# A change to a kernel

A Trainium2 kernel in raw Bass. Each change is traced through the code before it is run; then its result is given, and at the end why.

## The inputs

From the reference program:

~~~python
kernel_name = 'mk_early_fusion_d1_tok_img1024_r4_4831ce'
~~~

The reference program's inputs, by name, type and shape:

~~~text
x: float32 [16, 3, 96, 96]
txt: float32 [16, 32, 256]
L0_tok_cls_token: float32 [1, 1, 256]
L0_tok_cls_pos_embedding: float32 [1, 1, 256]
L0_tok_ln1_g: float32 [768]
L0_tok_ln1_b: float32 [768]
L0_tok_W: float32 [768, 256]
L0_tok_bias: float32 [256]
L0_tok_ln2_g: float32 [256]
L0_tok_ln2_b: float32 [256]
L0_attn_wq: float32 [256, 256]
L0_attn_wk: float32 [256, 256]
L0_attn_wv: float32 [256, 256]
L0_ffn_shared_up: float32 [1, 256, 1024]
L0_ffn_shared_down: float32 [1, 1024, 256]
L0_ffn_routed_up: float32 [8, 256, 1024]
L0_ffn_routed_down: float32 [8, 1024, 256]
L0_ffn_router_w: float32 [256, 8]
~~~

## The kernel

This version passes the check below. Parts that the changes do not touch are left out, as marked.

~~~python
from contextlib import ExitStack
import concourse.bass as bass
from concourse import mybir
F32 = mybir.dt.float32
F32R = mybir.dt.float32r
I32 = mybir.dt.int32
U32 = mybir.dt.uint32
ALU = mybir.AluOpType
ACT = mybir.ActivationFunctionType
AX = mybir.AxisListType
P = 128
NB, NPATCH, NTXT, D, F, NE = 16, 36, 32, 256, 1024, 8
SEQ = 1 + NPATCH + NTXT
T = NB * SEQ
PATCH = 768
# ... lines 16 to 26 stand in the diff
GT = GB * SEQ
QSCALE = 1.0 / 16.0
NT = -(-T // P)
TPAD = NT * P
ROWS = [min(P, T - P * i) for i in range(NT)]
LAG = 3
SG = 3
NSG = NT // SG
SN = SG * P
TILES = (2 * T - 1) // P + NE
CAP = -(-T // P)
RING = 4
HB = 5
EW = 2 * KD * F
UPW = KD * F
NX = NE + 1
# ... lines 43 to 49 left out
def fusion_layer(nc, patches, txt, cls_token, cls_pos, ln1_gb, tok_w, tok_bias, ln2_g, ln2_b,
                 wq, wk, wv, w_up, w_dn, router_w, c_mats, c_small, c_pe, c_rope, out):
# ... lines 52 to 54 left out
    def sb(name, shape, dt=F32, where=ctx, side="left"):
        return where.enter_context(nc.sbuf_tensor(name, shape, dt, side=side))
    def sem(name):
        return ctx.enter_context(nc.semaphore(name))
    xn_d = nc.dram_tensor("normalized_tokens", [T + P, D], F32).ap()
    base_d = nc.dram_tensor("residual_tokens", [T, D], F32).ap()
    with ctx:
# ... lines 62 to 94 left out
        hT = sb("hT", [P, 2, 2, KD, GT], F32R, where=turning)
        turning.close()
        xgT = sb("xgT", [P, 2, 2, KD, P], F32R)
        hg = sb("hg", [P, 2, F])
        xg = sb("xg", [P, 2, D])
        before_y = ExitStack()
        hn2 = sb("hn2", [SEQ, 2, GB, D], where=before_y)
        rout = sb("rout", [P, 8, NT * NE], where=before_y)
        rpick = sb("rpick", [P, 2, NT * NE], where=before_y)
        rsel = sb("rsel", [P, (NT + 1) * NE], where=before_y)
        rcmp = sb("rcmp", [P, NE * CAP], where=before_y)
        zero = sb("zero", [P, D], where=before_y)
        sb("gap2", [P, 152], where=before_y)
        base = sb("base", [P, NT, D], where=before_y)
        before_y.close()
        xy_all = sb("xy_all", [P, TILES, D])
# ... lines 111 to 123 stand in the diff
        rope = sb("rope", [P, 2, SEQ], where=slots12)
        ast = sb("ast", [SEQ, NG, GB, 6], where=slots12)
        amv = sb("amv", [SEQ, NG, GB, 2], where=slots12)
        ars = sb("ars", [SEQ, NG, GB], where=slots12)
        anb = sb("anb", [SEQ, NG, GB], where=slots12)
# ... lines 129 to 136 stand in the diff
        turned = ExitStack()
        lturn = sb("lturn", [NE, TPAD], where=turned)
        turned.close()
        in_lane = sb("in_lane", [P, 2 * NT, P], where=early)
        above = sb("above", [P, 2 * NT, TILES], where=early)
# ... lines 142 to 155 stand in the diff
        early.close()
        ring = sb("ring", [P, RING, 2, EW], F32R)
        hT_n = sb("hT_n", [P, 2, KD, TPAD], F32R, shared, "right")
# ... lines 159 to 165 stand in the diff
        s_pool = sem("pool_chain")
        half_ready = sem("half_ready")
        t_stats, t_rstd, t_shift = sem("t_stats"), sem("t_rstd"), sem("t_shift")
        t_normed, t_tr, t_aff, t_gain = sem("t_normed"), sem("t_tr"), sem("t_aff"), sem("t_gain")
        t_mm, t_stats2, t_rstd2, t_done = sem("t_mm"), sem("t_stats2"), sem("t_rstd2"), sem("t_done")
# ... lines 171 to 177 stand in the diff
        a_scores, a_sub, a_exp, a_pT, a_pTs = (sem(n) for n in ("a_scores", "a_sub", "a_exp", "a_pT", "a_pTs"))
        a_pv, a_h2 = sem("a_pv"), sem("a_h2")
        f_shift = sem("f_shift")
        f_stats, f_rstd, f_normed, f_base, f_tr, f_hi, f_lo = (
            sem(n) for n in ("f_stats", "f_rstd", "f_normed", "f_base", "f_tr", "f_hi", "f_lo"))
        pads, rws_ready, logits = sem("pads"), sem("rws_ready"), sem("logits")
        l_turned, l_taken = sem("l_turned"), sem("l_taken")
        r_sub, r_exp, r_mask, r_prefix, r_tiles = (
            sem(n) for n in ("r_sub", "r_exp", "r_mask", "r_prefix", "r_tiles"))
        r_told, r_table_mm, r_table = sem("r_told"), sem("r_table_mm"), sem("r_table")
        xn_out = [sem(f"xn_out{i}") for i in range(2)]
        base_kept, base_in = sem("base_kept"), [sem(f"base_in{q}") for q in range(NSG)]
        trash_in = sem("trash_in")
        rows_in = [sem(f"rows_in{i}") for i in range(4)]
        p_high = sem("p_high")
        slot_free = sem("slot_free")
        empty_row = sem("empty_row")
        w_in = [sem(f"w_in{i}") for i in range(2)]
        w_free, w_ready = sem("w_free"), sem("w_ready")
        s_up, s_act, s_lo, s_down, s_base = (sem(n) for n in ("s_up", "s_act", "s_lo", "s_down", "s_base"))
        x_in = [sem(f"x_in{i}") for i in range(2)]
        x_tr, x_hi, x_lo = sem("x_tr"), sem("x_hi"), sem("x_lo")
        e_up, e_act, e_tr, e_hi, e_lo = (sem(n) for n in ("e_up", "e_act", "e_tr", "e_hi", "e_lo"))
# ... lines 201 to 206 stand in the diff
        LANES, TABLE, TABLE_AT = 128, 256, 15
        hidden_bank, turned_bank = 2, 0
        up_bank, down_bank = (2, 3), (0, 1, 5)
        block = ctx.enter_context(nc.Block())
        def run_steps(eng, step):
            for s in range(-1, 3):
                step(s, s % 2, first=True, x=s >= 0, tr=s >= 0)
            pairs = (TILES - 2 - 3) // 2
            with eng.Fori(0, pairs) as i:
                for c in range(2):
                    step(2 * i + (3 + c), (3 + c) % 2)
            for s in range(3 + 2 * pairs, TILES + 1):
                step(s, s % 2, x=s + 2 < TILES, up=s + 1 < TILES, tr=s < TILES)
        @block.sync
        def _(sp):
# ... lines 222 to 237 stand in the diff
            for n, w in enumerate((wq, wk)):
                sp.dma_start(wqk[:, n, :, :], w.rearrange("(k p) d -> p k d", p=P)).then_inc(attn_w_in, 16)
            sp.dma_start(wvs[:, :, :], wv.rearrange("(k p) d -> p k d", p=P)).then_inc(attn_w_in, 16)
            sp.dma_start(rope[:, :, :], c_rope).then_inc(rope_in, 16)
            sp.wait_ge(cls_ready, 1)
# ... lines 243 to 255 stand in the diff
            sp.dma_start(xn_d[T:T + P, :], zero[:, :]).then_inc(trash_in, 16)
            def load_base(q):
                i0, i1 = SG * q, min(SG * (q + 1), T // P)
                sp.dma_start(base[:, i0:i1, :], base_d[P * i0:P * i1, :].rearrange("(i p) d -> p i d", p=P)).then_inc(base_in[q], 16)
            def keep_normed(g):
                sp.wait_ge(f_normed, g + 1)
                sp.dma_start(xn_d[GT * g:GT * (g + 1), :].rearrange("(b s) d -> s b d", s=SEQ),
                             hn2[:, g % 2, :, :]).then_inc(xn_out[g % 2], 16)
            def keep_base(g):
                sp.wait_ge(f_base, g + 1)
                sp.dma_start(base_d[GT * g:GT * (g + 1), :].rearrange("(b s) d -> s b d", s=SEQ),
                             h[:, GB * g:GB * (g + 1), :]).then_inc(base_kept, 16)
            for g in range(2):
                keep_normed(g)
                keep_base(g)
            sp.wait_ge(base_kept, 16 * GROUPS_OF[0])
# ... lines 272 to 274 left out
            for g in range(2, NG):
                keep_base(g)
                sp.wait_ge(base_kept, 16 * GROUPS_OF[g - 1])
                load_base(g - 1)
            sp.dma_start(base[0:ROWS[NT - 1], NT - 1, :], base_d[P * (NT - 1):T, :]).then_inc(base_in[NSG - 1], 16)
            def store_base(q):
                i0, i1 = SG * q, min(SG * (q + 1), T // P)
                sp.wait_ge(s_base, SG * (q + 1))
                sp.dma_start(out[P * i0:P * i1, :].rearrange("(i p) d -> p i d", p=P), base[:, i0:i1, :]).then_inc(base_out, 16)
            def place_rows(t):
                sp.wait_ge(rows_in[t % 4], 16 * (t // 4 + 1))
                if t >= 2:
                    sp.wait_ge(x_tr, t - 1)
                sp.dma_start(xg[:, t % 2, :], xy_all[:, t, :]).then_inc(x_in[t % 2], 16)
# ... lines 289 to 293 left out
            sp.dma_start(out[P * (NT - 1):T, :], base[0:ROWS[NT - 1], NT - 1, :]).then_inc(base_out, 16)
            for t in range(2, TILES):
                place_rows(t)
            sp.wait_ge(y_out, 16 * TILES)
        @block.gpsimd
        def _(pool):
# ... lines 300 to 311 left out
            def split(x, part, c0, c1):
                pool.wait_ge(w_in[part], 16 * (x + 1))
                hi, lo = (ring[:, x % RING, v, UPW * part + c0:UPW * part + c1] for v in range(2))
                link(nc.gpsimd.tensor_scalar(hi, stage[:, part, c0:c1], 1.0, 0.0, ALU.mult, ALU.add))
# ... lines 316 to 324 left out
                    pool.wait_ge(ffn_done, 1)
                split(x, part, 0, UPW).then_inc(w_free, 1)
                if part == 1:
                    turn_done(x)
                load_weights(2 * x + part + 2)
            link(nc.gpsimd.memset(half_neg[:, :], -0.5))
            pool.sem_inc(half_ready, 1)
            nc.gpsimd.memset(hT_n[:, :, :, T:TPAD].bitcast(F32), 0.0).then_inc(pads, 1)
            def root(o, i, n, done):
                nc.gpsimd.tensor_tensor(o, i, half_neg[0:n, 0:o.shape[-1]], ALU.pow).then_inc(done, 1)
            def attention_root(g):
                pool.wait_ge(a_stats, g + 1)
                root(ars[:, g, :], amv[:, g, :, 1], SEQ, a_rstd)
            def tok_root(i):
                pool.wait_ge(t_stats, i + 1)
                r = TROWS[i]
# ... lines 341 to 347 stand in the diff
                root(rs2[:, g, :], mv2[:, g, :, 1], SEQ, f_rstd)
            PIECE = UPW // 4
            def piece(x, n):
                part, k = n // 4, n % 4
                last = split(x, part, PIECE * k, PIECE * (k + 1))
                if k == 3:
                    last.then_inc(w_free, 1)
                    if part == 1:
                        turn_done(x)
                    load_weights(2 * x + part + 2)
            tok_root(0)
            tok_root(1)
            pool.wait_ge(cls_in, 32)
# ... lines 361 to 368 stand in the diff
            tok_root2(1)
# ... lines 370 to 383 stand in the diff
            attention_root(3)
            piece(0, 2)
            piece(0, 3)
            flat_root(0)
            piece(0, 4)
            piece(0, 5)
            flat_root(1)
            piece(0, 6)
            piece(0, 7)
            pool.wait_ge(a_v, NG)
            pool.wait_ge(a_rope, NG)
            piece(1, 0)
            piece(1, 1)
            flat_root(2)
            piece(1, 2)
            piece(1, 3)
# ... lines 400 to 409 left out
            def add_rows(t0, t1):
                for t in range(t0, t1):
# ... lines 412 to 415 left out
                    pool.indirect_dma_start(out, bass.IndirectOffsetOnAxis(ap=dest[:, t:t + 1].bitcast(U32), axis=0),
                                            xy_all[:, t, :], None, compute_op=ALU.add).then_inc(y_out, 16)
# ... lines 418 to 443 left out
            add_rows(0, TILES)
        @block.scalar
        def _(act):
            act.dma_start(mats[:, :, :], c_mats).then_inc(first_in, 16)
            act.dma_start(lngb[:, :, :], ln1_gb).then_inc(first_in, 16)
            act.wait_ge(half_ready, 1)
            nc.scalar.activation(warm[:, :], half_neg[:, 0:1], ACT.Identity)
            def tok_norm(i):
                act.wait_ge(t_shift, i + 1)
                r = TROWS[i]
                nc.scalar.activation(xp[0:r, i, :], xp[0:r, i, :], ACT.Identity, bias=tnb[0:r, i:i + 1],
                                     scale=trs[0:r, i:i + 1]).then_inc(t_normed, 1)
            def tok_turned(i):
                act.wait_ge(t_tr, i + 1)
                if i >= 2:
                    act.wait_ge(t_mm, i - 1)
# ... lines 460 to 466 stand in the diff
                act.wait_ge(attn_w_in, 48)
                nc.scalar.activation(wqk2[:, 0, :, :, :], wqk[:, :, :, :], ACT.Copy)
                nc.scalar.activation(wv2[:, 0, :, :], wvs[:, :, :], ACT.Copy).then_inc(a_whi, 1)
            def attention_norm(g):
                act.wait_ge(a_norm_in, g + 1)
                if g >= 1:
                    act.wait_ge(a_tr, g)
                for b in range(GB):
                    last = nc.scalar.activation(hn[:, b, :], h[:, GB * g + b, :], ACT.Identity,
                                                bias=anb[:, g, b:b + 1], scale=ars[:, g, b:b + 1])
                last.then_inc(a_normed, 1)
            def attention_copy(g):
                act.wait_ge(a_tr, g + 1)
                if g >= 2:
                    act.wait_ge(a_v, g - 1)
                nc.scalar.activation(hT[:, g % 2, 0, :, :], ps[:, 0:2, 0:GT], ACT.Copy).then_inc(a_hT, 1)
# ... lines 483 to 505 left out
                    act.wait_ge(f_tr, g - 1)
                    act.wait_ge(xn_out[g % 2], 16)
                for b in range(GB):
                    last = nc.scalar.activation(hn2[:, g % 2, b, :], h[:, GB * g + b, :], ACT.Identity,
                                                bias=nb2[:, g, b:b + 1], scale=rs2[:, g, b:b + 1])
                last.then_inc(f_normed, 1)
            def flat_base(g):
                for b in range(GB):
                    last = nc.scalar.activation(h[:, GB * g + b, :], h[:, GB * g + b, :], ACT.Identity,
                                                bias=nb2[:, g, b:b + 1], scale=sp2[:, g, b:b + 1])
                last.then_inc(f_base, 1)
            def flat_high(g):
                act.wait_ge(f_tr, g + 1)
                for c in range(KD):
                    nc.scalar.activation(hT_n[:, 0, c, GT * g:GT * (g + 1)], flat_ps(g, c), ACT.Copy).then_inc(f_hi, 1)
            tok_norm(0)
# ... lines 522 to 533 stand in the diff
            attention_values(0)
            attention_norm(2)
            for g in range(NG):
                attention_exp(g)
                attention_probs(g)
                if g + 2 < NG:
                    attention_copy(g + 2)
                if g >= 1:
                    flat_norm(g - 1)
                if g + 1 < NG:
                    attention_values(g + 1)
                if 1 <= g < NG - 1:
                    flat_high(g - 1)
                    flat_base(g - 1)
                if g + 3 < NG:
                    attention_norm(g + 3)
# ... lines 550 to 589 left out
            def x_high(s, c, first=False):
                act.wait_ge(x_tr, s + 3)
                if not (first and s < 0):
# ... lines 593 to 595 left out
            for s in (-2, -1):
                x_high(s, s % 2, first=True)
            def step(s, c, first=False, x=True, up=True, tr=True):
                if x:
                    x_high(s, c, first)
                if up:
                    if not (first and s < 1):
# ... lines 603 to 607 left out
                if tr:
                    if not (first and s < 2):
                        act.wait_ge(ffn_done, s)
                    for half in range(2):
                        act.wait_ge(e_tr, 2 * s + (1 + half))
                        nc.scalar.activation(hgT[:, c, 0, 4 * half:4 * half + 4, :],
                                             ps[:, turned_bank + half, :].rearrange("p (k t) -> p k t", k=4),
                                             ACT.Copy).then_inc(e_hi, 1)
            run_steps(act, step)
        @block.tensor
        def _(te):
            def transpose(o, i, n):
                return nc.tensor.transpose(o, i, ident[0:n, 0:n])
            def ring_place(turn):
                return nc.s_assert_within(turn % 4, 0, RING - 1,
                                          skip_runtime_bounds_check_because="eplace is made of a place in the ring")
            def tok_transposes(i):
                te.wait_ge(t_normed, i + 1)
                if i >= 2:
# ... lines 627 to 633 stand in the diff
                te.wait_ge(t_aff, i + 1)
                if i >= 2:
                    te.wait_ge(t_gain, i - 1)
                r = TROWS[i]
                o = ps[0:r, 4 + i % 2, 0:D]
                for c in range(KP):
                    nc.tensor.matmul(o, xT[:, i % 2, c, 0:r], tw[:, c, :], start=c == 0, stop=False)
                nc.tensor.matmul(o, ones[0:1, 0:r], biasr[:, :], start=False, stop=True).then_inc(t_mm, 1)
            def attention_transposes(g):
                te.wait_ge(a_normed, g + 1)
                if g >= 1:
                    te.wait_ge(a_low, g)
                if g >= 3:
                    te.wait_ge(a_h2, g - 2)
                for b in range(GB):
                    for c in range(KD):
                        last = transpose(ps[:, c, SEQ * b:SEQ * (b + 1)], hn[:, b, P * c:P * (c + 1)], SEQ)
                last.then_inc(a_tr, 1)
            def attention_qk(g):
# ... lines 653 to 659 stand in the diff
                    if g >= 3 and eo == 0:
                        te.wait_ge(f_lo, g - 2)
                    for w in range(2):
                        last = split_product(ps[:, 2 + 2 * eo + w, 0:GT],
                                             [([wqk2[:, v, w, c, P * eo:P * (eo + 1)] for v in range(2)],
                                               [hT[:, g % 2, v, c, :] for v in range(2)]) for c in range(KD)])
                last.then_inc(a_qk, 1)
            def attention_v(g):
                if g >= 1:
                    te.wait_ge(a_exp, g)
                    te.wait_ge(a_pTs, g)
                for b in (2, 3, 0, 1):
                    last = split_product(ps[0:SEQ, 6 + b // 2, D * (b % 2):D * (b % 2 + 1)],
                                         [([hT[:, g % 2, v, c, SEQ * b:SEQ * (b + 1)] for v in range(2)],
                                           [wv2[:, v, c, :] for v in range(2)]) for c in range(KD)])
                last.then_inc(a_v, 1)
# ... lines 676 to 709 left out
            def x_transposes(s, c, first=False):
                te.wait_ge(x_in[c], 8 * s + (32 - 8 * c))
                if not (first and s < -1):
# ... lines 713 to 752 left out
                        te.wait_ge(a_h2, NG)
                        te.wait_ge(f_lo, 3)
                    elif f == 0:
                        te.wait_ge(s_base, SG * q)
                    for j in range(SG):
                        a = [hid[:, n % HB, v, P * j:P * (j + 1)] for v in range(2)]
                        b = [ring[:, 0, v, UPW + D * f:UPW + D * (f + 1)] for v in range(2)]
                        for m, (x, y) in enumerate(((0, 0), (0, 1), (1, 0))):
                            last = nc.tensor.matmul(ps[:, down_bank[j], 0:D], a[x], b[y], start=f == 0 and m == 0,
                                                    stop=f == KF - 1 and m == 2)
                    last.then_inc(s_down, 1)
            def shared_steps(n0, n1):
                for n in range(n0, n1):
                    shared_up(n, n + 1)
                    shared_down(n - LAG, n - LAG + 1)
            te.wait_ge(first_in, 32)
# ... lines 769 to 776 stand in the diff
                tok_product(i)
            attention_qk(0)
            attention_transposes(1)
            attention_v(0)
            attention_scores(0)
            for g in range(NG - 1):
                attention_qk(g + 1)
                attention_probs(g)
                if g + 2 < NG:
                    attention_transposes(g + 2)
                attention_v(g + 1)
                attention_out(g)
                if g >= 1:
                    flat_transposes(g - 1)
                attention_scores(g + 1)
            te.wait_ge(w_ready, 4)
# ... lines 793 to 810 left out
            for i in range(NT):
                nc.tensor.matmul(ps[:, 6, NE * (i + 1):NE * (NT + 1)].rearrange("p (n e) -> p n e", e=NE), ones,
                                 rsel[:, NE * i:NE * (i + 1)].unsqueeze(1).to_broadcast([P, NT - i, NE]),
# ... lines 814 to 826 left out
            for n in range(NSG * KF - LAG, NSG * KF):
                shared_down(n, n + 1)
                if n + 1 < NSG * KF:
                    x_transposes(n + 1 - NSG * KF, (n + 1 - NSG * KF) % 2, first=True)
            te.wait_ge(s_down, NSG * KF)
            te.sem_inc(ffn_done, 1)
            def step(s, c, first=False, x=True, up=True, tr=True):
                if x:
                    x_transposes(s, c, first)
                if up:
                    te.wait_ge(x_lo, s + 2)
                    if first and s == -1:
# ... lines 839 to 844 left out
                    for half in range(2):
                        if not (first and s < 0):
# ... lines 847 to 851 left out
                if tr:
                    if first and s == 0:
                        te.wait_ge(s_base, NT)
                    for half in range(2):
                        te.wait_ge(e_act, 2 * s + (1 + half))
                        if not (first and s < 1):
# ... lines 858 to 862 left out
                if not (first and s < 1):
                    te.wait_ge(e_lo, 2 * s)
                    if not (first and s < 2):
# ... lines 866 to 875 left out
        def _(dve):
# ... lines 877 to 881 left out
                dve.wait_ge(s_dve, link_count[0])
            def tok_stats(i):
                dve.wait_ge(patches_in[i], 16)
                r = TROWS[i]
                for j in range(2):
                    last = v.bn_stats(tst[0:r, i, 6 * j:6 * j + 6], xp[0:r, i, 384 * j:384 * (j + 1)])
                link(last)
                link(v.bn_aggr(tmv[0:r, i, :], tst[0:r, i, :]))
                v.tensor_scalar(tmv[0:r, i, 1:2], tmv[0:r, i, 1:2], EPS, None, ALU.add).then_inc(t_stats, 1)
            def tok_shift(i):
                dve.wait_ge(t_rstd, i + 1)
                r = TROWS[i]
                v.scalar_tensor_tensor(out=tnb[0:r, i:i + 1], in0=tmv[0:r, i, 0:1], scalar=-1.0, in1=trs[0:r, i:i + 1],
                                       op0=ALU.mult, op1=ALU.mult).then_inc(t_shift, 1)
            def tok_stats2(i):
                dve.wait_ge(t_mm, i + 1)
# ... lines 898 to 905 stand in the diff
                v.tensor_scalar(tmv[0:r, n, 1:2], tmv[0:r, n, 1:2], EPS, None, ALU.add).then_inc(t_stats2, 1)
                v.scalar_tensor_tensor(out=tt[0:r, i % 3, :], in0=o, scalar=tmv[0:r, n, 0:1], in1=vecs[0:r, 0, :],
                                       op0=ALU.subtract, op1=ALU.mult).then_inc(t_gain, 1)
            def tok_end(i):
                dve.wait_ge(t_rstd2, i + 1)
# ... lines 911 to 923 stand in the diff
                    last = v.bn_stats(ast[:, g, b, :], h[:, GB * g + b, :])
                link(last)
                for b in range(GB):
                    last = v.bn_aggr(amv[:, g, b, :], ast[:, g, b, :])
                link(last)
                v.tensor_scalar(amv[:, g, :, 1], amv[:, g, :, 1], EPS, None, ALU.add).then_inc(a_stats, 1)
            def attention_bias(g):
                dve.wait_ge(a_rstd, g + 1)
                v.scalar_tensor_tensor(out=anb[:, g, :], in0=amv[:, g, :, 0], scalar=-1.0, in1=ars[:, g, :],
                                       op0=ALU.mult, op1=ALU.mult).then_inc(a_norm_in, 1)
            def attention_low(g):
                dve.wait_ge(a_hT, g + 1)
                v.tensor_tensor(hT[:, g % 2, 1, :, :], ps[:, 0:2, 0:GT], hT[:, g % 2, 0, :, :].bitcast(F32),
                                ALU.subtract).then_inc(a_low, 1)
            def attention_weights():
                dve.wait_ge(a_whi, 1)
# ... lines 940 to 951 left out
            def attention_rope(g):
                v.tensor_tensor(qk[:, 0, :, :], qk[:, 0, :, :], ps[:, 4:6, 0:GT], ALU.add)
# ... lines 954 to 962 left out
            def attention_end(g):
                dve.wait_ge(a_pv, g + 1)
                for b in range(GB):
                    last = v.scalar_tensor_tensor(
                        out=h[:, GB * g + b, :], in0=ps[0:SEQ, b // 2, D * (b % 2):D * (b % 2 + 1)],
                        scalar=asm[:, 2, b:b + 1], in1=h[:, GB * g + b, :], op0=ALU.mult, op1=ALU.add)
                last.then_inc(a_h2, 1)
            def flat_stats(g):
# ... lines 971 to 977 left out
                v.tensor_scalar(mv2[:, g, :, 1], mv2[:, g, :, 1], EPS, None, ALU.add).then_inc(f_stats, 1)
            def flat_shift(g):
                dve.wait_ge(f_rstd, g + 1)
                v.tensor_scalar(sp2[:, g, :], rs2[:, g, :], 1.0, None, ALU.add)
                v.scalar_tensor_tensor(out=nb2[:, g, :], in0=mv2[:, g, :, 0], scalar=-1.0, in1=rs2[:, g, :],
                                       op0=ALU.mult, op1=ALU.mult).then_inc(f_shift, 1)
            def flat_low(g):
                cols = slice(GT * g, GT * (g + 1))
                for c in range(KD):
                    dve.wait_ge(f_hi, KD * g + c + 1)
                    last = v.tensor_tensor(hT_n[:, 1, c, cols], flat_ps(g, c), hT_n[:, 0, c, cols].bitcast(F32), ALU.subtract)
                last.then_inc(f_lo, 1)
            tok_stats(0)
            tok_shift(0)
            tok_stats(1)
# ... lines 993 to 1015 stand in the diff
            v.tensor_scalar(token[:, :], small[:, S_TOK:S_TOK + NT], -float(T + P), None, ALU.add)
            dve.wait_ge(router_in, 16)
            link(v.tensor_copy(rws[:, 0, :, :], rw[:, :, :]))
            v.tensor_tensor(rws[:, 1, :, :], rw[:, :, :], rws[:, 0, :, :].bitcast(F32), ALU.subtract).then_inc(rws_ready, 1)
            def shared_parts(n0, n1):
                for n in range(n0, n1):
                    dve.wait_ge(s_act, n + 1)
                    v.tensor_tensor(hid[:, n % HB, 1, :], ps[:, up_bank[n % 2], 0:SN], hid[:, n % HB, 0, :].bitcast(F32),
                                    ALU.subtract).then_inc(s_lo, 1)
            def shared_end(i0, i1):
                for i in range(i0, i1):
                    dve.wait_ge(s_down, KF * (i // SG + 1))
                    dve.wait_ge(base_in[i // SG], 16 * (1 + i // SG // (NSG - 1)))
                    r = ROWS[i]
                    v.tensor_tensor(base[0:r, i, :], base[0:r, i, :], ps[0:r, down_bank[i % SG], 0:D], ALU.add).then_inc(s_base, 1)
# ... lines 1031 to 1066 left out
            over_e = lambda a: a.unsqueeze(2).to_broadcast([P, NT, NE])
            rank = small[:, S_RANK:S_RANK + NE].unsqueeze(1).to_broadcast([P, NT, NE])
# ... lines 1069 to 1073 left out
            link(v.tensor_reduce(rsm[:, 1, :], n3(rout[:, 1, :]), AX.X, ALU.add))
# ... lines 1075 to 1077 left out
            for k in range(2):
# ... lines 1079 to 1085 left out
                if k == 0:
                    link(v.scalar_tensor_tensor(out=rout[:, 3, :], in0=pick, scalar=-2.0, in1=pk,
                                                op0=ALU.mult, op1=ALU.add))
                    shared_parts(7, 8)
            link(v.tensor_tensor(rsel[:, 0:NE * NT], rpick[:, 0, :], rpick[:, 1, :], ALU.add))
# ... lines 1091 to 1098 left out
            v.tensor_scalar(lanes[:, :], ps[:, 6, LANES:LANES + P], -float(P), None, ALU.add)
            c3 = rcmp[:, :].rearrange("p (e k) -> p e k", k=CAP)
            link(v.tensor_tensor(c3, rtab[:, 0, :].unsqueeze(2).to_broadcast([P, NE, CAP]),
                                 small[:, S_THR:S_THR + CAP].unsqueeze(1).to_broadcast([P, NE, CAP]), ALU.is_gt))
            link(v.tensor_reduce(rtab[:, 1, :], c3, AX.X, ALU.add))
            link(v.tensor_tensor_scan(rtab[:, 2, :], small[:, S_ONE:S_ONE + NE], rtab[:, 1, :], 0.0, ALU.mult, ALU.add))
            link(v.tensor_tensor(rtab[:, 3, :], rtab[:, 2, :], rtab[:, 1, :], ALU.subtract))
            link(v.tensor_scalar(rtab[:, 3, :], rtab[:, 3, :], float(P), None, ALU.mult))
            link(v.tensor_tensor(n3(rout[:, 5, :]), n3(ps[:, 6, 0:NE * NT]),
                                 rtab[:, 3, :].unsqueeze(1).to_broadcast([P, NT, NE]), ALU.add))
            shared_parts(10, 11)
            for k in range(2):
                link(v.tensor_tensor(rout[:, 6 + k, :], rout[:, 5, :], rpick[:, k, :], ALU.mult))
                last = v.tensor_reduce(slot[:, NT * k:NT * (k + 1)], n3(rout[:, 6 + k, :]), AX.X, ALU.add)
# ... lines 1113 to 1115 left out
            link(v.tensor_tensor(above[:, :, :], slot[:, :].unsqueeze(2).to_broadcast([P, TO, TILES]),
                                 tile_from[:, :].unsqueeze(1).to_broadcast([P, TO, TILES]), ALU.is_ge))
            link(v.tensor_reduce(turn_count[:, :], above[:, :, :], AX.X, ALU.add))
            link(v.scalar_tensor_tensor(out=lane[:, :], in0=turn_count[:, :], scalar=-float(P), in1=slot[:, :],
                                        op0=ALU.mult, op1=ALU.add))
# ... lines 1121 to 1123 left out
            link(v.tensor_tensor(mark[:, :].rearrange("p (k n) -> p k n", k=2),
                                 token[:, :].unsqueeze(1).to_broadcast([P, 2, NT]),
                                 lane[:, :].rearrange("p (k n) -> p k n", k=2), ALU.subtract))
            v.tensor_tensor(told[:, :, 0, :], in_tile[:, :, :], mark[:, :].unsqueeze(2).to_broadcast([P, TO, TILES]), ALU.mult)
            v.tensor_tensor(told[:, :, 1, :], in_tile[:, :, :],
                            rsm[:, 3:5, :].rearrange("p k n -> p (k n)").unsqueeze(2).to_broadcast([P, TO, TILES]), ALU.mult)
            shared_parts(12, 13)
            v.tensor_tensor(in_lane[:, :, :], lanes[:, :].unsqueeze(1).to_broadcast([P, TO, P]),
                            lane[:, :].unsqueeze(2).to_broadcast([P, TO, P]), ALU.is_equal).then_inc(r_told, 1)
            shared_parts(13, TABLE_AT)
            e3 = ecmp[:, :].rearrange("p (t e) -> p t e", e=NE)
            link(v.tensor_tensor(e3, small[:, S_TILE:S_TILE + TILES].unsqueeze(2).to_broadcast([P, TILES, NE]),
                                 rtab[:, 2, :].unsqueeze(1).to_broadcast([P, TILES, NE]), ALU.is_ge))
            link(v.tensor_reduce(etab[:, :], e3, AX.X, ALU.add))
# ... lines 1138 to 1140 left out
            link(v.tensor_tensor(ekeep[:, 0, :], ekeep[:, 0, :], ekeep[:, 1, :], ALU.add))
            link(v.tensor_scalar(ekeep[:, 1, :], etab[0:1, :], 5.0, 5.0, ALU.mult, ALU.add))
            v.tensor_tensor(eplace[:, :], ekeep[:, 0, :], ekeep[:, 1, :], ALU.add).then_inc(r_tiles, 1)
            tile_no = small[0:1, S_TILE:S_TILE + TILES]
            link(v.tensor_tensor(e3[0:1], e3[0:1], rtab[0:1, 2, :].unsqueeze(1).to_broadcast([1, TILES, NE]), ALU.mult))
# ... lines 1146 to 1152 left out
            v.tensor_scalar(dest[:, :], ps[:, 6, TABLE:TABLE + TILES], small[:, S_SPARE:S_SPARE + 1], None,
                            ALU.add).then_inc(r_table, 1)
# ... lines 1155 to 1171 left out
            def x_low(s, c, first=False):
# ... lines 1173 to 1176 left out
            for s in (-2, -1):
                x_low(s, s % 2, first=True)
            shared_end(2 * SG, NT)
            def step(s, c, first=False, x=True, up=True, tr=True):
                if x:
                    x_low(s, c, first)
# ... lines 1183 to 1189 left out
                if not (first and s < 1):
# ... lines 1191 to 1194 left out
def kernel(**inputs):
# ... lines 1196 to 1200 left out
    side, ps = 6, 16
    patches = a["x"].reshape(NB, 3, side, ps, side, ps).transpose(0, 2, 4, 3, 5, 1).reshape(NB * NPATCH, PATCH)
# ... lines 1203 to 1207 left out
    tok = P * np.arange(NT + 1)[None, :] + k[:, None]
    tok[:, NT] = T + k
    row = lambda x: np.broadcast_to(np.asarray(x)[None, :], (P, len(x)))
    small = np.concatenate([tok[:, :NT] < T, row(NE - np.arange(NE)), row(np.r_[-1, P * np.arange(1, CAP)]), row(np.arange(TILES)),
                            tok, row(np.ones(NE))], 1).astype(f32)
# ... lines 1213 to 1216 left out
    pe = pe[np.arange(NB * NPATCH) % NPATCH].reshape(NTOK, TOK, D).transpose(1, 0, 2)
# ... lines 1218 to 1220 left out
    arrays = {
        "patches": patches, "txt": a["txt"], "cls_token": a["tok_cls_token"].reshape(1, D),
        "cls_pos": a["tok_cls_pos_embedding"].reshape(1, D), "ln1_gb": np.stack([a["tok_ln1_g"], a["tok_ln1_b"]]).reshape(2, KP, P).transpose(2, 0, 1),
# ... lines 1224 to 1227 left out
        "router_w": a["ffn_router_w"], "c_mats": mats, "c_small": small, "c_pe": pe, "c_rope": rope,
# ... lines 1229 to 1237 left out
    return r.results[0]["out_tokens"][:T].reshape(NB, SEQ, D)
~~~

## The check

Each version is built for the chip and then run in the instruction-level simulator with its race detector on. The run must end, and the outputs must be finite and agree with the reference within bounds. A version can fail by a data race, a semaphore race, a deadlock, NaN or inf, wrong values, a read of memory that it has not written, or a refusal by the build. The simulator fills memory that was never written with NaN and refuses most reads of bytes that still belong to an earlier tile.

## Change 1, to the kernel above

~~~diff
--- before.py
+++ after.py
@@ -16,11 +16,9 @@
 EPS = 1e-5
 KD = D // P
 KF = F // P
-IMGS = 3
-TILE = IMGS * NPATCH
-TOK = 96
-NTOK = -(-NB // IMGS)
-TROWS = [min(TILE, NB * NPATCH - TILE * i) for i in range(NTOK)]
+TOK, NTOK = 96, 6
+NPT = -(-NB * NPATCH // P)
+TROWS = [min(P, NB * NPATCH - P * i) for i in range(NPT)]
 KP = PATCH // P
 GB = 4
 NG = NB // GB
@@ -111,13 +109,13 @@
         ring0 = early.enter_context(nc.sbuf_tensor("ring0", [P, 2 * EW], F32))
         n = KP * D
         tw = ring0[:, 0:n].rearrange("p (k d) -> p k d", k=KP)
-        pe = ring0[0:TILE, n:n + D]
-        n += D
+        pe = ring0[:, n:n + NPT * D].rearrange("p (i d) -> p i d", i=NPT)
+        n += NPT * D
         wqk = ring0[:, n:n + 2 * KD * D].rearrange("p (w k d) -> p w k d", w=2, k=KD)
         n += 2 * KD * D
         wvs = ring0[:, n:n + KD * D].rearrange("p (k d) -> p k d", k=KD)
         slots12 = ExitStack()
-        xp = sb("xp", [TILE, NTOK, PATCH], where=slots12)
+        xp = sb("xp", [P, NPT, PATCH], where=slots12)
         lngb = sb("lngb", [P, 2, KP], where=slots12)
         wqk2 = sb("wqk2", [P, 2, 2, KD, D], F32R, where=slots12)
         wv2 = sb("wv2", [P, 2, KD, D], F32R, where=slots12)
@@ -129,8 +127,8 @@
         pr = sb("pr", [SEQ, GB, SEQ], where=slots12)
         asm = sb("asm", [SEQ, 3, GB], where=slots12)
         prT = sb("prT", [SEQ, GB, SEQ], where=slots12)
+        hn = sb("hn", [SEQ, GB, D], where=slots12)
         h = sb("h", [SEQ, NB, D], where=slots12)
-        hn = sb("hn", [SEQ, GB, D], where=slots12)
         vv = sb("vv", [SEQ, 2, GB, D], where=slots12)
         slots12.close()
         sb("slots12", [P, 4 * EW], where=early)
@@ -142,14 +140,14 @@
         in_tile = sb("in_tile", [P, 2 * NT, TILES], where=early)
         told = sb("told", [P, 2 * NT, 2, TILES], where=early)
         tok = ExitStack()
-        xT = sb("xT", [P, 2, KP, TILE], where=tok)
-        tt = sb("tt", [TILE, 3, D], where=tok)
-        vecs = sb("vecs", [TILE, 2, D], where=tok)
+        xT = sb("xT", [P, 2, KP, P], where=tok)
+        tt = sb("tt", [P, 3, D], where=tok)
+        vecs = sb("vecs", [P, 2, D], where=tok)
         biasr = sb("biasr", [1, D], where=tok)
-        tst = sb("tst", [TILE, 2 * NTOK, 12], where=tok)
-        tmv = sb("tmv", [TILE, 2 * NTOK, 2], where=tok)
-        trs = sb("trs", [TILE, 2 * NTOK], where=tok)
-        tnb = sb("tnb", [TILE, NTOK], where=tok)
+        tst = sb("tst", [P, 2 * NPT, 12], where=tok)
+        tmv = sb("tmv", [P, 2 * NPT, 2], where=tok)
+        trs = sb("trs", [P, 2 * NPT], where=tok)
+        tnb = sb("tnb", [P, NPT], where=tok)
         clsr = sb("clsr", [1, 3, D], where=tok)
         tok.close()
         hid = sb("hid", [P, HB, 2, SN], F32R, where=early)
@@ -159,7 +157,7 @@
         shared.close()
         hgT = sb("hgT", [P, 2, 2, KF, P], F32R, side="right")
         ps = ctx.enter_context(nc.psum_tensor("ps", [P, 8, 512], F32))
-        patches_in = [sem(f"patches_in{i}") for i in range(NTOK)]
+        patches_in = [sem(f"patches_in{i}") for i in range(NPT)]
         tok_w_in, tok_vec_in, consts_in = sem("tok_w_in"), sem("tok_vec_in"), sem("consts_in")
         attn_w_in, cls_in, router_in = sem("attn_w_in"), sem("cls_in"), sem("router_in")
         s_dve = sem("dve_chain")
@@ -171,7 +169,7 @@
         bias_in, pe_ready = sem("bias_in"), sem("pe_ready")
         cls_ready, first_in = sem("cls_ready"), sem("first_in")
         pe_in, rope_in, text_in = sem("pe_in"), sem("rope_in"), sem("text_in")
-        img_in = [sem(f"img_in{i}") for i in range(NTOK)]
+        img_in = [sem(f"img_in{i}") for i in range(NPT)]
         a_stats, a_rstd, a_normed, a_tr, a_hT = (sem(n) for n in ("a_stats", "a_rstd", "a_normed", "a_tr", "a_hT"))
         a_norm_in, a_low, a_whi, a_w = sem("a_norm_in"), sem("a_low"), sem("a_whi"), sem("a_w")
         a_qk, a_rope, a_v, a_vs = (sem(n) for n in ("a_qk", "a_rope", "a_v", "a_vs"))
@@ -201,6 +199,13 @@
         ffn_done, y_ready, y_out = sem("ffn_done"), sem("y_ready"), sem("y_out")
         r_additions = sem("r_additions")
         base_out, rows_free = sem("base_out"), sem("rows_free")
+        def parts_of(i):
+            p, parts = P * i, []
+            while p < P * i + TROWS[i]:
+                n = min(NPATCH - p % NPATCH, P * i + TROWS[i] - p)
+                parts.append((p // NPATCH, p % NPATCH, p - P * i, n))
+                p += n
+            return parts
         def flat_ps(g, c):
             bank = ((2, 3), (2, 3), (4, 5), (4, 6))[g][c]
             return ps[:, bank, 0:GT]
@@ -222,16 +227,20 @@
             def load_patches(i0, i1):
                 for i in range(i0, i1):
                     r = TROWS[i]
-                    sp.dma_start(xp[0:r, i, :], patches[TILE * i:TILE * i + r, :]).then_inc(patches_in[i], 16)
+                    sp.dma_start(xp[0:r, i, :], patches[P * i:P * i + r, :]).then_inc(patches_in[i], 16)
             load_patches(0, 2)
             sp.dma_start(tw[:, :, :], tok_w.rearrange("(k p) d -> p k d", p=P)).then_inc(tok_w_in, 16)
             load_patches(2, 3)
             sp.dma_start(biasr[:, :], tok_bias).then_inc(bias_in, 16)
             for n, v in enumerate((ln2_g, ln2_b)):
-                sp.dma_start(vecs[:, n, :], v.partition_broadcast(TILE)).then_inc(tok_vec_in, 16)
-            sp.dma_start(pe[0:TOK, :], c_pe[:, 0, :]).then_inc(pe_in, 16)
-            sp.dma_start(pe[TOK:TILE, :], c_pe[24:NPATCH, 0, :]).then_inc(pe_in, 16)
-            load_patches(3, NTOK)
+                sp.dma_start(vecs[:, n, :], v.partition_broadcast(P)).then_inc(tok_vec_in, 16)
+            load_patches(3, NPT)
+            for i in range(NPT):
+                p = P * i
+                while p < P * i + TROWS[i]:
+                    n = min(TOK - p % TOK, P * i + TROWS[i] - p)
+                    sp.dma_start(pe[p - P * i:p - P * i + n, i, :], c_pe[p % TOK:p % TOK + n, p // TOK, :]).then_inc(pe_in, 16)
+                    p += n
             sp.dma_start(clsr[:, 0, :], cls_token).then_inc(cls_in, 16)
             sp.dma_start(clsr[:, 1, :], cls_pos).then_inc(cls_in, 16)
             sp.dma_start(h[1 + NPATCH:SEQ, :, :], txt.rearrange("b s d -> s b d")).then_inc(text_in, 16)
@@ -243,13 +252,12 @@
             sp.dma_start(h[0:1, :, :], clsr[0:1, 2:3, :].to_broadcast([1, NB, D])).then_inc(text_in, 16)
             def place_images(i):
                 sp.wait_ge(t_done, i + 1)
-                for j in range(TROWS[i] // NPATCH):
-                    sp.dma_start(h[1:1 + NPATCH, IMGS * i + j, :],
-                                 tt[NPATCH * j:NPATCH * (j + 1), i % 3, :]).then_inc(img_in[i], 16)
+                for b, first, row, n in parts_of(i):
+                    sp.dma_start(h[1 + first:1 + first + n, b, :], tt[row:row + n, i % 3, :]).then_inc(img_in[i], 16)
             place_images(0)
             sp.dma_start(small[:, :], c_small).then_inc(consts_in, 16)
             sp.dma_start(rw[:, :, :], router_w.rearrange("(k p) e -> p k e", p=P)).then_inc(router_in, 16)
-            for i in range(1, NTOK):
+            for i in range(1, NPT):
                 place_images(i)
             sp.wait_ge(empty_row, 1)
             sp.dma_start(out[T:T + P, :], zero[:, :]).then_inc(trash_in, 16)
@@ -341,7 +349,7 @@
                 root(trs[0:r, i:i + 1], tmv[0:r, i, 1:2], r, t_rstd)
             def tok_root2(i):
                 pool.wait_ge(t_stats2, i + 1)
-                r, n = TROWS[i], NTOK + i
+                r, n = TROWS[i], NPT + i
                 root(trs[0:r, n:n + 1], tmv[0:r, n, 1:2], r, t_rstd2)
             def flat_root(g):
                 pool.wait_ge(f_stats, g + 1)
@@ -361,8 +369,11 @@
             nc.gpsimd.tensor_tensor(clsr[:, 2, :], clsr[:, 0, :], clsr[:, 1, :], ALU.add).then_inc(cls_ready, 1)
             tok_root(2)
             pool.wait_ge(tok_vec_in, 32)
-            pool.wait_ge(pe_in, 32)
-            nc.gpsimd.tensor_tensor(pe[:, :], pe[:, :], vecs[:, 1, :], ALU.add).then_inc(pe_ready, 1)
+            pool.wait_ge(pe_in, 16 * 9)
+            nc.gpsimd.tensor_tensor(pe[:, 0:NPT - 1, :], pe[:, 0:NPT - 1, :],
+                                    vecs[:, 1, :].unsqueeze(1).to_broadcast([P, NPT - 1, D]), ALU.add)
+            n = TROWS[NPT - 1]
+            nc.gpsimd.tensor_tensor(pe[0:n, NPT - 1, :], pe[0:n, NPT - 1, :], vecs[0:n, 1, :], ALU.add).then_inc(pe_ready, 1)
             tok_root2(0)
             tok_root(3)
             load_weights(0)
@@ -370,14 +381,12 @@
             tok_root(4)
             load_weights(1)
             tok_root2(2)
-            tok_root(5)
+            attention_root(0)
             tok_root2(3)
-            attention_root(0)
+            attention_root(1)
             tok_root2(4)
-            attention_root(1)
-            tok_root2(5)
             pool.wait_ge(a_w, 1)
-            pool.wait_ge(t_mm, NTOK)
+            pool.wait_ge(t_mm, NPT)
             attention_root(2)
             piece(0, 0)
             piece(0, 1)
@@ -460,7 +469,7 @@
                 r = TROWS[i]
                 for c in range(KP):
                     last = nc.scalar.activation(xT[:, i % 2, c, 0:r],
-                                                ps[:, 2 + 4 * (i % 2) + c // 3, TILE * (c % 3):TILE * (c % 3) + r],
+                                                ps[:, 2 + 4 * (i % 2) + c // 3, P * (c % 3):P * (c % 3) + r],
                                                 ACT.Identity, bias=lngb[:, 1, c:c + 1], scale=lngb[:, 0, c:c + 1])
                 last.then_inc(t_aff, 1)
             def attention_weights():
@@ -522,12 +531,12 @@
             act.wait_ge(first_in, 32)
             tok_norm(1)
             tok_turned(0)
-            for i in range(2, NTOK):
+            for i in range(2, NPT):
                 tok_norm(i)
                 tok_turned(i - 1)
             attention_weights()
             attention_norm(0)
-            tok_turned(NTOK - 1)
+            tok_turned(NPT - 1)
             attention_copy(0)
             attention_norm(1)
             attention_copy(1)
@@ -627,7 +636,7 @@
                     te.wait_ge(t_aff, i - 1)
                 r = TROWS[i]
                 for c in range(KP):
-                    last = transpose(ps[:, 2 + 4 * (i % 2) + c // 3, TILE * (c % 3):TILE * (c % 3) + r],
+                    last = transpose(ps[:, 2 + 4 * (i % 2) + c // 3, P * (c % 3):P * (c % 3) + r],
                                      xp[0:r, i, P * c:P * (c + 1)], r)
                 last.then_inc(t_tr, 1)
             def tok_product(i):
@@ -653,7 +662,7 @@
                 te.wait_ge(a_low, g + 1)
                 if g == 0:
                     te.wait_ge(a_w, 1)
-                    te.wait_ge(t_gain, NTOK)
+                    te.wait_ge(t_gain, NPT)
                 else:
                     te.wait_ge(a_rope, g)
                 for eo in (1, 0):
@@ -769,8 +778,8 @@
             tok_transposes(0)
             te.wait_ge(tok_w_in, 16)
             te.wait_ge(bias_in, 16)
-            for i in range(NTOK):
-                if i + 1 < NTOK:
+            for i in range(NPT):
+                if i + 1 < NPT:
                     tok_transposes(i + 1)
                 else:
                     attention_transposes(0)
@@ -898,8 +907,8 @@
                 if i == 0:
                     dve.wait_ge(tok_vec_in, 32)
                 if i >= 3:
-                    dve.wait_ge(img_in[i - 3], 16 * IMGS)
-                r, n = TROWS[i], NTOK + i
+                    dve.wait_ge(img_in[i - 3], 16 * len(parts_of(i - 3)))
+                r, n = TROWS[i], NPT + i
                 o = ps[0:r, 4 + i % 2, 0:D]
                 link(v.bn_stats(tst[0:r, n, 0:6], o))
                 link(v.bn_aggr(tmv[0:r, n, :], tst[0:r, n, 0:6]))
@@ -911,13 +920,13 @@
                 dve.wait_ge(t_gain, i + 1)
                 if i == 0:
                     dve.wait_ge(pe_ready, 1)
-                r, n = TROWS[i], NTOK + i
-                v.scalar_tensor_tensor(out=tt[0:r, i % 3, :], in0=tt[0:r, i % 3, :], scalar=trs[0:r, n:n + 1], in1=pe[0:r, :],
+                r, n = TROWS[i], NPT + i
+                v.scalar_tensor_tensor(out=tt[0:r, i % 3, :], in0=tt[0:r, i % 3, :], scalar=trs[0:r, n:n + 1], in1=pe[0:r, i, :],
                                        op0=ALU.mult, op1=ALU.add).then_inc(t_done, 1)
             cos, sin = (rope[:, n:n + 1, :].unsqueeze(1).to_broadcast([P, 4, GB, SEQ]) for n in range(2))
             def attention_front(g):
-                for i in range(GB * g // IMGS, (GB * g + GB - 1) // IMGS + 1):
-                    dve.wait_ge(img_in[i], 16 * (TROWS[i] // NPATCH))
+                for i in range(GB * g * NPATCH // P, (GB * (g + 1) * NPATCH - 1) // P + 1):
+                    dve.wait_ge(img_in[i], 16 * len(parts_of(i)))
                 if g == 0:
                     dve.wait_ge(text_in, 32)
                 for b in range(GB):
@@ -993,23 +1002,23 @@
             tok_stats(2)
             tok_shift(1)
             tok_shift(2)
-            for i in range(3, NTOK):
+            for i in range(3, NPT):
                 tok_stats2(i - 3)
                 tok_stats(i)
                 tok_end(i - 3)
                 tok_shift(i)
-            tok_stats2(3)
+            tok_stats2(2)
             attention_front(0)
-            tok_end(3)
+            tok_end(2)
             attention_bias(0)
             attention_weights()
-            tok_stats2(4)
+            tok_stats2(3)
             attention_front(1)
-            tok_end(4)
+            tok_end(3)
             attention_bias(1)
             attention_low(0)
-            tok_stats2(5)
-            tok_end(5)
+            tok_stats2(4)
+            tok_end(4)
             dve.wait_ge(consts_in, 16)
             v.memset(zero[:, :], 0.0).then_inc(empty_row, 1)
             v.tensor_scalar(tile_from[:, :], small[:, S_TILE:S_TILE + TILES], float(P), None, ALU.mult)
~~~

### Trace

1. Hunks, in order.
   - Constants: IMGS and TILE go; NPT = 5, TROWS = [128,128,128,128,64]; TOK = 96 and NTOK = 6 stay.
   - `ring0`: `pe` becomes [P, 5, D], which moves `wqk` and `wvs`.
   - `slots12`: `xp` becomes [P, 5, 768]; `hn` is allocated before `h`.
   - `tok` tensors: P rows and NPT counts.
   - Semaphore lists `patches_in` and `img_in` have length 5; `parts_of` is new.
   - SP: patch loads, `vecs` broadcast, `pe` loads, image placement.
   - Pool: tok_root2 index, `pe` addition, root order.
   - ACT and PE: PSUM column step P, loops over NPT.
   - DVE: `img_in` counts, `pe[0:r, i, :]`, order of the tail.

2. Do the pieces cover the patches? 576 = 4*128 + 64.
   - `parts_of(0)`: images 0, 1, 2 (36 each) and 20 of image 3, 4 parts.
   - `parts_of(1)`: p = 128, 128 % 36 = 20, so 16 of image 3, then 36, 36, 36, then 4 of image 7: 5 parts.
   - `parts_of(2)`: 32, 36, 36, 24: 4 parts.
   - `parts_of(3)`: 12, 36, 36, 36, 8: 5 parts.
   - `parts_of(4)`: 28 and 36: 2 parts.
   
   The destination rows `1 + first` onward stay within 1..36. Waits use `16 * len(parts_of(i))`, the full total on each semaphore, so no partial DMA count is relied on.

3. `pe` loads: tile 0 splits 96+32, tile 1 64+64, tile 2 32+96, tile 3 96+32, tile 4 64. That is nine DMAs, matching `pool.wait_ge(pe_in, 16 * 9)`. Row p comes from `c_pe[p % TOK, p // TOK]`; the host builds `reshape(NTOK, TOK, D).transpose(1, 0, 2)`, so the mapping is right, with highest index 575 // 96 = 5.

4. Does the addition read unwritten rows? The first Pool op takes tiles 0..3 at 128 rows; the second takes `pe[0:64, 4, :]`. All of that is loaded, and `vecs` is full 128 rows after 32. Only the second op increments `pe_ready`, and it has no rows on cores 4 to 7. The skill's GPSIMD page says an instruction completes when all eight cores are done, idle cores included, and the tensor-engine page calls each Q7 strict FIFO. The first op's writes therefore precede the second's completion. The two write disjoint columns and neither reads the other's output.

5. `ring0` offsets in floats: tw 0:1536, pe 1536:2816, wqk 2816:3840, wvs 3840:4352, of 8192. Now wvs crosses EW = 4096, so the low half of `piece(0, 0)`, 4096:4608, lands on it. Pool waits `a_w` 1 first. ACT reads wvs before `a_whi`, which DVE's attention_weights awaits. The line that increments `a_w` is left out, but PE waits for `a_w` 1 in attention_qk(0), before it uses wqk2 and wv2. `tw` is closed by `t_mm` 5. `pe` is first hit by `piece(0, 3)`, 1536:2048, after attention_root(3): `a_stats` 4 needs attention_front(3), which waits `img_in[4]`, hence `t_done` 5. Ordered.

6. `slots12` offsets before rounding: xp ends 3840, lngb 3852, wqk2 5900, wv2 6924, rope 7062, ast 7158, amv 7190, ars 7206, anb 7222, pr 7498, asm 7510, prT 7786, hn 8810, h 12906, vv 14954, below 16384. Ring slot 1 is 0:8192, so h lies wholly in slot 2, and the swap leaves only hn across the line. hn's last reader is attention_transposes(3), before `a_v` 4.

7. What about pr, asm and prT, now wholly in slot 1? The low half of `piece(1, 6)` covers 7168:7680 and that of `piece(1, 7)` 7680:8192. Formerly pr began near 7990 and only piece(1, 7) met it. The printed pieces (1,0)..(1,3) reach hi 0:2048 and lo 4096:6144: dead xp, lngb excluded, wqk2 and wv2, done at `a_v` NG. Lines 400 to 409, holding pieces 4 to 7, are left out. flat_root(3), if it keeps the printed alternation, waits flat_stats(3), which follows attention_end(3). This stays the main unseen point; no printed line shows a fault.

8. `tok` space: 1536+768+512+256+120+20+10+5+768 = 3995 floats, starting at 24576+2304+450+450+900 = 28680, ending 32675, under the ring's 32768 with 372 bytes left before rounding. hid ends at 32520, so clsr runs past it, yet still within the ring. hid is written in the shared steps, long after tok's readers.

9. PSUM: transposes use columns to 3*128 = 384 of 512, banks 2, 3 or 6, 7. Tile 4 is now last and even: banks 2, 3 for transposes, bank 4 for the product. attention_qk(0) writes banks 4, 5, 2, 3. It waits `t_gain` 5, which retires bank 4's readers. Banks 2, 3 are read by tok_turned(4), whose `t_aff` 5 product(4) awaits earlier on PE. attention_v(0) uses 6, 7, free at `t_aff` 4.

10. Deadlock walk.
    - DVE: loop i = 3, 4 runs stats2(0), stats(3), end(0), shift(3), stats2(1), stats(4), end(1), shift(4); then stats2(2), front(0).
    - front(0) needs `img_in[0]` and `img_in[1]`, from end(0) and end(1).
    - Pool gives root2(2), then attention_root(0); DVE end(2) and bias(0) follow.
    - ACT does attention_weights after turned(3), then norm(0), turned(4); PE has product(3) before attention_transposes(0).
    - stats2(3) needs `t_mm` 4, met; front(1) needs `img_in[1]`, `img_in[2]`, met by end(2).
    - Pool root2(3) precedes attention_root(1), and DVE stats2(3) precedes front(1).
    - low(0) needs attention_copy(0), after turned(4), which needs `t_mm` 3. stats2(4) needs product(4), which needs `t_gain` 3. No cycle.

11. `tt` reuse: stats2(3) waits `img_in[0]` 64 and stats2(4) waits `img_in[1]` 80, each before writing slots 0 and 1. front(2) covers tiles 2..3 (288//128, 431//128), front(3) tiles 3..4. Image 3's tail in tile 1 is covered by front(0).

12. Operands: `ident` and `ones` are sliced to 128 at most, and `ones` already yields 128 output partitions at bank 6. All engine operands begin at partition 0. PE's last tile has 64 rows.

13. Weighing: the riskiest access is the new `pe` layout beneath ring slot 0, closed by attention_root(3) ahead of `piece(0, 3)` and by `a_w` for wvs. The residual risk is a race of piece(1, 6) against pr in unseen lines. The forecast is a pass.

Verdict before the run: it passes the check (chance of passing: 80 in 100).

### Result

The version passed the check.

## Why change 1 passed

A near version failed with a data race:

~~~text
RaceCondition: Single-core race (core 0)
WRITE(ring) without proper synchronization with prior op READ(h) that updates base_kept to 16, but this WRITE only waited on base_kept >= 0. The prior op is SDMA packets on HWDGE queue of SP (qSPDynamicHW) engines 0,1,2 (#51 on engine 0).
Prior Instruction I-112 :  SP DMACopy wait:S[f_base]>=1 out=[dt.float32@residual_tokens_set:[[256, 69], [17664, 4], [1, 256]]] in=[dt.float32@h_set:[[4096, 69], [256, 4], [1, 256]]] queue=qSPDynamicHW mode=Copy oob_is_err=True cce_op=AluOpType.bypass single_packet=False ant_dge_precooked=True  update:S[base_kept]+=16
[cut]
~~~

From that version to this one:

~~~diff
--- before.py
+++ after.py
@@ -128,6 +128,6 @@
         asm = sb("asm", [SEQ, 3, GB], where=slots12)
         prT = sb("prT", [SEQ, GB, SEQ], where=slots12)
+        hn = sb("hn", [SEQ, GB, D], where=slots12)
         h = sb("h", [SEQ, NB, D], where=slots12)
-        hn = sb("hn", [SEQ, GB, D], where=slots12)
         vv = sb("vv", [SEQ, 2, GB, D], where=slots12)
         slots12.close()
~~~

Shrinking `xp` from 6 to 5 tiles of 768 floats moves everything after it in `slots12` down by 768. `slots12` lies under ring slots 1 and 2, 8192 floats per partition each (`2 * EW`). In the passing kernel `h` began at 8554 before rounding, so it lay in slot 2 and slot 1's pieces never met it; that placement protected it.

With the shrunk `xp` and the old order, `h` would begin at 7786 before rounding. About its first 400 floats, image 0 and part of image 1, would fall in slot 1. The low half of `piece(1, 7)` covers 7680:8192. The message shows a WRITE(ring) that waited for `base_kept` >= 0 only, against instruction I-112 reading `h` for group 0 (`wait:S[f_base]>=1`). The writer is not named; it is likely that piece.

The line that keeps this version right is `hn = sb("hn", ...)` placed before `h`: its 1024 floats put `h` at 8810 before rounding. Now `hn` crosses the boundary, but its last reader is attention_transposes(3), ahead of attention_v(3) on the tensor queue, and Pool runs `pool.wait_ge(a_v, NG)` before `piece(1, 0)`.

The deciding rule is in the code and the message: a read by DMA must be known complete before an engine reuses the bytes, here by a wait on its completion count, and `base_kept` is not waited for by that write. The DMA page of the Trainium skill states only the nearest rule, for a DMA that reads what an earlier DMA wrote: wait for the earlier one's completion semaphore.

The trace in hindsight. Step 6 decided it: its sums place `h` at 8810:12906, wholly in slot 2, and close `hn` by `a_v`. It did not say what `h` below 8192 would meet, the store that counts on `base_kept`; step 13 instead ranked `pe` as riskiest.

Step 7 rested on left-out lines for pieces 4 to 7 and on a guessed place for flat_root(3); the run found no race on `pr`, `asm` or `prT` there. In step 5 the line that increments `a_w` is left out too. Step 4's claim about two Pool instructions passed in the simulator, which settles nothing about the chip.

To carry over. When a shrunken tensor shifts others laid under ring slots, recompute which slot each one now falls in, and check that every reader of a tensor that crosses a boundary, DMA stores included, is waited for before that slot is written.
